# Set-up reordering: the G product and its bias column computed ahead of the path branch, the preparation semaphore split in two, and the order of the paired statistics in the Vector loop

A Trainium2 kernel in raw Bass, reviewed for correctness before it was run.

## The reference

~~~python
import numpy as np
import jax
import jax.numpy as jnp
def _softmax(x, axis=-1):
    return jax.nn.softmax(x, axis=axis)
def _gelu(x):
    return jax.nn.gelu(x, approximate=True)
def _silu(x):
    return jax.nn.silu(x)
def _sigmoid(x):
    return jax.nn.sigmoid(x)
def _layernorm(x, axis=-1, eps=1e-05):
    m = jnp.mean(x, axis=axis, keepdims=True)
    v = jnp.var(x, axis=axis, keepdims=True)
    return (x - m) / jnp.sqrt(v + eps)
def _scatter_add(tgt, idx, src, axis=0):
    return tgt.at[idx].add(src)
def _segment_sum(src, seg, n):
    return jax.ops.segment_sum(src, seg, n)
kernel_name = 'mk_adj_preln_d1_adj_r2_99074b'
def setup_inputs(seed: int=0):
    np.random.seed(seed)
    _w = jnp.asarray
    def _rec_inputs():
        import jax
        import jax.numpy as jnp
        _gk = jax.random.key(seed)
        x = -0.0005207 + 1.001 * jax.random.normal(jax.random.fold_in(_gk, 1), (4096, 256), jnp.float32)
        _a = jax.random.bernoulli(jax.random.fold_in(_gk, 2), 0.000488281, (4096, 4096))
        _a = jnp.logical_or(_a, jnp.swapaxes(_a, -1, -2))
        _a = jnp.logical_or(_a, jnp.eye(4096, dtype=bool))
        _af = _a.astype(jnp.float32)
        _af = _af * jax.random.uniform(jax.random.fold_in(_gk, 3), (4096, 4096), jnp.float32, 0.05, 5.41998)
        adj = _af
        return (x, adj)
    x, adj = _rec_inputs()
    def _L0_gnn_setup():
        import jax, jax.numpy as jnp
        import numpy as np
        N = 2048
        DIM_IN = 256
        DIM_Q = 256
        DIM_K = 256
        N_GRAPHS = 32
        key = jax.random.key(seed)
        ks = jax.random.split(key, 9)
        x = jax.random.normal(ks[0], (N, DIM_IN), dtype=jnp.float32)
        b = jax.random.normal(ks[1], (N, N), dtype=jnp.float32)
        edge_encoding = jax.random.normal(ks[2], (N, N), dtype=jnp.float32)
        ptr = jnp.arange(N_GRAPHS + 1, dtype=jnp.int64) * (N // N_GRAPHS)
        s_in = 1.0 / np.sqrt(DIM_IN)
        Wq = jax.random.normal(ks[3], (DIM_Q, DIM_IN), dtype=jnp.float32) * s_in
        bq = jnp.zeros((DIM_Q,), dtype=jnp.float32)
        Wk = jax.random.normal(ks[4], (DIM_K, DIM_IN), dtype=jnp.float32) * s_in
        bk = jnp.zeros((DIM_K,), dtype=jnp.float32)
        Wv = jax.random.normal(ks[5], (DIM_K, DIM_IN), dtype=jnp.float32) * s_in
        bv = jnp.zeros((DIM_K,), dtype=jnp.float32)
        return {'x': x, 'b': b, 'edge_encoding': edge_encoding, 'ptr': ptr, 'Wq': Wq, 'bq': bq, 'Wk': Wk, 'bk': bk, 'Wv': Wv, 'bv': bv}
    _L0_gnn_all = _L0_gnn_setup()
    _L0_gnn_in = {k: v for k, v in _L0_gnn_all.items() if k in ('ptr', 'Wq', 'bq', 'Wk', 'bk', 'Wv', 'bv')}
    del _L0_gnn_all
    return {'x': x, 'adj': adj, 'L0_gnn_ptr': _L0_gnn_in['ptr'], 'L0_gnn_Wq': _L0_gnn_in['Wq'], 'L0_gnn_bq': _L0_gnn_in['bq'], 'L0_gnn_Wk': _L0_gnn_in['Wk'], 'L0_gnn_bk': _L0_gnn_in['bk'], 'L0_gnn_Wv': _L0_gnn_in['Wv'], 'L0_gnn_bv': _L0_gnn_in['bv']}
def reference(x, adj, L0_gnn_ptr, L0_gnn_Wq, L0_gnn_bq, L0_gnn_Wk, L0_gnn_bk, L0_gnn_Wv, L0_gnn_bv):
    import jax
    import jax.numpy as jnp
    def _L0_gnn_ref(x, b, edge_encoding, ptr, Wq, bq, Wk, bk, Wv, bv):
        import jax, jax.numpy as jnp
        import numpy as np
        N = 2048
        DIM_IN = 256
        DIM_Q = 256
        DIM_K = 256
        N_GRAPHS = 32
        n = x.shape[0]
        graph_id = jnp.searchsorted(ptr, jnp.arange(n), side='right') - 1
        mask = graph_id[:, None] == graph_id[None, :]
        query = x @ Wq.T + bq
        key = x @ Wk.T + bk
        value = x @ Wv.T + bv
        scale = 1.0 / jnp.sqrt(jnp.float32(query.shape[-1]))
        a = jnp.where(mask, query @ key.T * scale, 0.0)
        scores = (a + b + edge_encoding) * jnp.where(mask, 1.0, -1000000.0)
        softmax = jax.nn.softmax(scores, axis=-1) * mask
        return softmax @ value
    h = jnp.maximum(_layernorm(x, axis=-1), 0.0)
    x = x + _L0_gnn_ref(h, adj, adj, L0_gnn_ptr, L0_gnn_Wq, L0_gnn_bq, L0_gnn_Wk, L0_gnn_bk, L0_gnn_Wv, L0_gnn_bv)
    return x
_drawn_inputs = setup_inputs
def setup_inputs(seed=0):
    import zlib
    import numpy as np
    out = dict(_drawn_inputs(seed))
    spreads = {'L0_gnn_bq': (0.0, 0.8), 'L0_gnn_bk': (0.0, 0.8), 'L0_gnn_bv': (0.0, 0.1)}
    factors = {}
    for name, (base, spread) in spreads.items():
        noise = np.random.default_rng([zlib.crc32(name.encode()), seed]).standard_normal(out[name].shape)
        drawn = base * np.exp(spread * noise) if base else spread * noise
        out[name] = jnp.asarray(drawn.astype(out[name].dtype))
    for name, factor in factors.items():
        out[name] = (out[name] * factor).astype(out[name].dtype)
    return out
~~~

## The kernel before

This version passed the check below.

Parts that the change does not touch are left out, as marked.

~~~python
from contextlib import ExitStack
import concourse.bass as bass
from concourse import mybir
P = 128
BIG = 3.0e38
FAR = 1.0e30
FARTHEST = 1.5e38
OFF_SCALE = 2.0e6
EPS = 1e-5
ALU = mybir.AluOpType
ACT = mybir.ActivationFunctionType
AX = mybir.AxisListType
F32 = mybir.dt.float32
F32R = mybir.dt.float32r
I32 = mybir.dt.int32
def build_program(nc, x, adj, ptr, Wq, bq, Wk, bk, Wv, bv, out):
    N, D = x.shape
    H = N // 2
    NT = H // P
    NG = ptr.shape[0]
    GS = H // (ptr.shape[0] - 1)
    KD = D // P
    CH = 512
    NC = H // CH
    KB = CH // P
    GT = N // P
    GC = N // CH
    DU = D + 1
    SC = 1.0 / float(D) ** 0.5
    with ExitStack() as ctx:
        def sb(name, shape, dt=F32, to=ctx):
            return to.enter_context(nc.sbuf_tensor(name, shape, dt))
        def ps(name):
            return ctx.enter_context(nc.psum_tensor(name, [P, 512], F32))
        def sem(name):
            return ctx.enter_context(nc.semaphore(name))
# ... lines 37 to 40 left out
        out_bank = ps("out_bank")
        m0 = ps("m0")
        m1 = ps("m1")
        x_big = sb("x_big", [P, NT, D])
        x_small = sb("x_small", [P, 2, D])
        probs = sb("probs", [P, H])
        G32 = sb("G32", [P, KD, D])
        WvT = sb("WvT", [P, KD, DU])
        bias_row = sb("bias_row", [P, DU])
        c_col = sb("c_col", [P, KD])
        c_wide = sb("c_wide", [P, KD, P])
        ident = sb("ident", [P, P])
        cap = sb("cap", [P, P])
        floor = sb("floor", [P, P])
        bq_col = sb("bq_col", [P, KD])
        bk_col = sb("bk_col", [P, KD])
        half = sb("half", [P, 1])
        W_sb = probs[:, 0:3 * KD * D].rearrange("p (w c d) -> p w c d", w=3, c=KD)
        Wq_sb, Wk_sb, Wv_sb = W_sb[:, 0], W_sb[:, 1], W_sb[:, 2]
        bq_wide = probs[:, 3 * KD * D:3 * KD * D + KD * P].rearrange("p (c d) -> p c d", c=KD)
        moments_two = sb("moments_two", [P, 2, 2, 6])
# ... lines 62 to 77 left out
        with ExitStack() as regular:
# ... lines 79 to 87 left out
            PT_lo = sb("PT_lo", [P, NC, CH], F32R, to=regular)
            G_hi = sb("G_hi", [P, KD, D], F32R, to=regular)
            G_lo = sb("G_lo", [P, KD, D], F32R, to=regular)
            Qb32 = sb("Qb32", [P, KD, P], to=regular)
# ... lines 92 to 109 left out
            g_graph = sb("g_graph", [P, N], to=general)
            g_adj = sb("g_adj", [P, N], to=general)
            g_in = sb("g_in", [P, N], to=general)
            g_z = sb("g_z", [P, N], to=general)
            g_rows = sb("g_rows", [P, N // P], to=general)
            g_row_id = sb("g_row_id", [P, N // P], I32, to=general)
            g_ptr = sb("g_ptr", [P, NG], to=general)
            g_row = sb("g_row", [P, 3], to=general)
            g_sum = sb("g_sum", [P, GC + 2], to=general)
            g_key_id = g_z[:].bitcast(I32)
        w_in = sem("w_in")
        x_in = [sem("x_in_first"), sem("x_in_rest")]
        ptr_in = sem("ptr_in")
        ptr_id = sem("ptr_id")
        ptr_step = sem("ptr_step")
        path_known = sem("path_known")
        w_wide = sem("w_wide")
        const_ready = sem("const_ready")
        ident_ready = sem("ident_ready")
        prep_psum = sem("prep_psum")
        prep_done = sem("prep_done")
        c_done = sem("c_done")
        c_spread = sem("c_spread")
        G_psum = sem("G_psum")
        G_step = sem("G_step")
        g_clear = sem("g_clear")
        moments_done = sem2("moments_done")
        mean_done = sem2("mean_done")
        var_ready = sem2("var_ready")
        rstd_ready = sem2("rstd_ready")
        xn_ready = sem2("xn_ready")
        bias_step = sem("bias_step")
        p_moments = sem2("p_moments")
        p_mean = sem2("p_mean")
        p_var = sem2("p_var")
        p_rstd = sem2("p_rstd")
        p_xn = sem2("p_xn")
        p_turned = sem2("p_turned")
        p_h32 = sem2("p_h32")
        p_hi = sem2("p_hi")
        p_lo = sem2("p_lo")
# ... lines 151 to 210 left out
        LAST = NT // 2 - 1
        TWO = NT // 4
        FIRST = 4
        G_BOUND = GC + 9
        G_STEPS = G_BOUND + 5
# ... lines 216 to 229 left out
        def _(sp):
            sp.dma_start(ptr_row[:], ptr.rearrange("(a d) -> a d", a=1).broadcast_to([P, NG])
                         ).then_inc(ptr_in, 16)
            for w, dst in ((Wq, Wq_sb), (Wk, Wk_sb), (Wv, Wv_sb)):
                sp.dma_start(dst, w.rearrange("(c p) d -> p c d", p=P)).then_inc(w_in, 16)
            sp.dma_start(bq_col[:], bq.rearrange("(c p) -> p c", p=P),
                         allow_slow_non_contiguous=True).then_inc(w_in, 16)
            sp.dma_start(bk_col[:], bk.rearrange("(c p) -> p c", p=P),
# ... lines 238 to 262 left out
                sp.wait_ge(g_graphs, 1)
                sp.dma_start(g_adj[:], g_rows_of(adj, 0)).then_inc(g_adj_in, 16)
                sp.dma_start(x_small[:, 1, :], g_rows_of(x, 0)).then_inc(g_x_in, 16)
                with sp.Fori(1, GT) as t:
                    sp.wait_ge(g_out, t)
                    sp.dma_start(g_rows_of(out, t - 1), out_s[:, 0, :]).then_inc(g_stored, 16)
                    sp.wait_ge(g_stored, t * 16)
                    sp.dma_start(g_adj[:], g_rows_of(adj, t)).then_inc(g_adj_in, 16)
                    sp.dma_start(x_small[:, 1, :], g_rows_of(x, t)).then_inc(g_x_in, 16)
                sp.wait_ge(g_out, GT)
                sp.dma_start(g_rows_of(out, GT - 1), out_s[:, 0, :]).then_inc(g_stored, 16)
                sp.wait_ge(g_stored, GT * 16)
        @block.scalar
        def _(act):
            for q in range(2):
                act.sem_inc(adj_s_free[q], 1)
                act.sem_inc(adj_b_free[q], 1)
                act.sem_inc(p_hi[q], 1)
            act.wait_ge(prep_psum, 1)
            act.activation(WvT[:, :, 0:D], m1[:, 0:KD * D].rearrange("p (c d) -> p c d", c=KD),
                           ACT.Copy).then_inc(prep_done, 1)
            def take_G():
                act.wait_ge(G_psum, 2)
                act.activation(c_col[:], m1[:, 0:KD], ACT.Copy, scale=SC / 2).then_inc(c_done, 1)
                act.activation(G32[:].rearrange("p c d -> p (c d)"), m0[:, 0:KD * D], ACT.Copy,
                               scale=SC / 2).then_inc(G_step, 1)
                act.wait_ge(c_done, 1)
                for c in range(KD):
                    last = act.activation(c_wide[:, c, :], ident[:], ACT.Identity,
                                          bias=c_col[:, c:c + 1], scale=0.0)
                last.then_inc(c_spread, 1)
            with act.If(regular_ptr(act)):
                def turn_in(u, q):
                    act.wait_ge(p_lo[q], u + 1)
                    act.wait_ge(p_turned[q], u + 1)
                    src = score_bank[q][:]
                    act.activation(hT_two[q], src, ACT.Relu).then_inc(p_h32[q], 1)
                    act.activation(hT_hi[:, :, bass.ds((u * 2 + q) * 2 * P, 2 * P)],
                                   src.rearrange("p (c d) -> p c d", c=KD), ACT.Relu
                                   ).then_inc(p_hi[q], 1)
                def before(u, q, up, un):
                    if un is not None:
                        turn_in(un, 1 - q)
                    twos = fixed(act, u + 1)
                    act.wait_ge(prep_done, 2)
                    act.wait_ge(p_vpsum[q], twos)
                    for i in range(2):
                        last = act.activation(V_hi[:, bass.ds((u * 2 + q) * 2 + i, 1), :],
                                              V_two_bank[q][i][:, 0:D].rearrange("p (i d) -> p i d", i=1),
                                              ACT.Copy)
                    last.then_inc(p_vhi[q], 1)
                    if up is None:
                        take_G()
                        act.activation(G_hi[:].rearrange("p c d -> p (c d)"), m0[:, 0:KD * D], ACT.Copy,
                                       scale=SC / 2).then_inc(G_step, 1)
                turn_in(0, 0)
                alternate(act, NT // 2, before)
                def q_big(u, q):
                    act.wait_ge(b_qpsum[q], u + 1)
                    for c in range(KD):
                        last = act.activation(Qb32[:, c, :], m1[:, c * P:(c + 1) * P], ACT.Identity,
                                              bias=c_col[:, c:c + 1])
                    last.then_inc(b_q32[q], 1)
                q_big(0, 0)
                def turn_in_small(u, q):
                    act.wait_ge(s_turned[q], u + 1)
                    act.activation(hT[:, q].rearrange("p c d -> p (c d)"), m1[:, 0:D], ACT.Relu
                                   ).then_inc(s_hT[q], 1)
                turn_in_small(0, 0)
                def off_small(q, i):
                    a = adj_small[q][:, i * H:(i + 1) * H]
                    act.activation(a, a, ACT.Exp, bias=bound_s[:, q, 2:3], scale=-1.0,
                                   accum_out=sum_s[:, q, 1 + i:2 + i]
                                   ).then_inc(s_outside[q] if i == 0 else adj_s_free[q], 1)
                def exp_big(q, i):
                    act.activation(probs[:, i * H // 2:(i + 1) * H // 2],
                                   adj_big[q][:, H + i * H // 2:H + (i + 1) * H // 2], ACT.Exp,
                                   bias=bound_b[:, q, 5:6], scale=-1.0,
                                   accum_out=sum_b[:, q, i:i + 1]).then_inc(b_probs[q], 1)
                def body(u, q, up, un):
                    act.wait_ge(s_stat[q], u + 1)
                    act.activation(diag[:, q, :], diag[:, q, :], ACT.Exp, bias=bound_s[:, q, 1:2],
                                   scale=-1.0, accum_out=sum_s[:, q, 0:1]).then_inc(s_probs[q], 1)
                    if un is not None:
                        q_big(un, 1 - q)
                    off_small(q, 0)
                    act.wait_ge(s_tpsum[q], u + 1)
                    act.copy(PsT[:, q, :], m1[:, 0:P]).then_inc(s_pT[q], 1)
                    act.wait_ge(b_stat[q], u + 1)
                    exp_big(q, 0)
                    off_small(q, 1)
                    exp_big(q, 1)
                    if un is not None:
                        turn_in_small(un, 1 - q)
                    for c in range(NC):
                        act.wait_ge(b_tpsum[q], u * NC + (c + 1))
                        if up is not None:
                            act.wait_ge(b_pv[1 - q], up * NC + (c + 1))
                        act.copy(PT_hi[:, c, :], turn_bank[c % 2][:])
                        if c >= 2:
                            act.wait_ge(b_pT[q], u * NC + (c - 1))
                        elif up is not None:
                            act.wait_ge(b_pT[1 - q], up * NC + (c + 3))
                        act.copy(PT32[:, c % 2, :], turn_bank[c % 2][:]).then_inc(b_pT32[q], 1)
                    act.activation(adj_big[q][:, 0:H], adj_big[q][:, 0:H], ACT.Exp,
                                   bias=bound_b[:, q, 6:7], scale=-1.0,
                                   accum_out=sum_b[:, q, 2:3]).then_inc(adj_b_free[q], 1)
                    if up is not None:
                        store(up, 1 - q)
                def store(u, q):
                    act.wait_ge(s_out[q], u + 2)
                    act.dma_start(out[bass.ds((u * 2 + q) * P, P), :], out_s[:, q, :]
                                  ).then_inc(s_stored[q], 16)
                    act.wait_ge(b_out[q], u + 2)
                    act.dma_start(out[bass.ds((u * 2 + q) * P + H, P), :], out_b[:, q, :]
                                  ).then_inc(b_stored[q], 16)
                alternate(act, NT, body)
                store(LAST, 1)
                for q in range(2):
                    act.wait_ge(s_stored[q], 16 * (NT // 2 + 1))
                    act.wait_ge(b_stored[q], 16 * (NT // 2 + 1))
            with act.Else():
                take_G()
                with act.Fori(0, GT) as t:
                    act.wait_ge(s_turned[0], t + 1)
                    act.activation(hT[:, 0].rearrange("p c d -> p (c d)"), m0[:, 0:D], ACT.Relu)
                    act.activation(g_hT[:, :, bass.ds(t * P, P)],
                                   m0[:, 0:D].rearrange("p (c d) -> p c d", c=KD), ACT.Relu
                                   ).then_inc(s_hT[0], 1)
                with act.Fori(0, GT) as t:
                    act.wait_ge(g_step, t * G_STEPS + G_BOUND)
                    for c in range(GC):
                        a = g_z[:, c * CH:(c + 1) * CH]
                        last = act.activation(a, a, ACT.Exp, bias=g_row[:, 2:3], scale=-1.0,
                                              accum_out=g_sum[:, c:c + 1])
                    last.then_inc(g_exp, 1)
                    for c in range(GC):
                        act.wait_ge(g_tpsum, t * GC + (c + 1))
                        act.copy(g_adj[:, c * CH:(c + 1) * CH], turn_bank[c % 2][:]
                                 ).then_inc(g_turned, 1)
        @block.gpsimd
        def _(pool):
            for q in range(2):
                pool.sem_inc(p_lo[q], 1)
            pool.memset(ident[:], 0.0).then_inc(ident_ready, 1)
            pool.wait_ge(ident_ready, 1)
            pool.affine_select(out=ident[:], in_=ident[:], compare_op=ALU.not_equal, fill=1.0, base=0,
                               pattern=[[-1, P]], channel_multiplier=1).then_inc(ident_ready, 1)
            pool.memset(half[:], -0.5).then_inc(ident_ready, 1)
# ... lines 412 to 418 left out
            with pool.If(regular_ptr(pool)):
# ... lines 420 to 432 left out
                with pool.Fori(0, TWO - 2) as u:
                    for q in range(2):
                        split_two(u, q)
                        root_two(u + 2, q)
                pool.wait_ge(G_step, 2)
                pool.tensor_tensor(G_lo[:], G32[:], G_hi[:].bitcast(F32), ALU.subtract
                                   ).then_inc(G_step, 1)
                split_two(TWO - 2, 0)
                split_two(TWO - 2, 1)
# ... lines 442 to 453 left out
                q_split(0, 0)
                def body(u, q, up, un):
                    if un is not None:
                        root(un + 1, 1 - q)
                        q_split(un, 1 - q)
# ... lines 459 to 470 left out
        def _(dve):
# ... lines 472 to 480 left out
            dve.wait_ge(ptr_step, 1)
            dve.tensor_reduce(path[:], ptr_same[:], AX.X, ALU.min).then_inc(path_known, 1)
            dve.memset(cap[:], -FAR).then_inc(const_ready, 1)
            dve.memset(floor[:], -BIG).then_inc(const_ready, 1)
            dve.wait_ge(const_ready, 2)
            for g in range(P // GS):
                s = slice(g * GS, (g + 1) * GS)
                dve.memset(cap[s, s], BIG)
                last = dve.memset(floor[s, s], FAR)
            last.then_inc(const_ready, 1)
            dve.wait_ge(const_ready, 3)
            dve.wait_ge(w_in, 6 * 16)
            for c in range(KD):
                last = dve.tensor_scalar(bq_wide[:, c, :], cap[:], 0.0, bq_col[:, c:c + 1], ALU.mult,
                                         ALU.add)
            last.then_inc(w_wide, 1)
            def take_u():
                dve.wait_ge(prep_psum, 2)
                dve.tensor_scalar(WvT[:, :, D], out_bank[:, 0:KD], SC, None, ALU.mult)
                dve.tensor_scalar(bias_row[:, D:DU], out_bank[:, KD:KD + 1], SC, None, ALU.mult
                                  ).then_inc(prep_done, 1)
            def statistics(src, count, q):
                dve.bn_stats(moments[:, q, :], src).then_inc(moments_done[q], 1)
                count = fixed(dve, count)
                dve.wait_ge(const_ready, 3)
                dve.wait_ge(moments_done[q], count)
                dve.bn_aggr(mean_var[:, q, :], moments[:, q, :]).then_inc(mean_done[q], 1)
                dve.wait_ge(mean_done[q], count)
                dve.tensor_scalar(var_eps[:, q:q + 1], mean_var[:, q, 1:2], EPS, None, ALU.add
                                  ).then_inc(var_ready[q], 1)
            def normalize(src, count, q):
                dve.wait_ge(rstd_ready[q], count)
                dve.tensor_scalar(xn[:, q, :], src, mean_var[:, q, 0:1], rstd[:, q:q + 1],
                                  ALU.subtract, ALU.mult).then_inc(xn_ready[q], 1)
            with dve.If(regular_ptr(dve)):
                def stat_two(u, q):
                    for i in range(2):
                        last = dve.bn_stats(moments_two[:, q, i, :],
                                            x_big[:, bass.ds((u * 2 + q) * 2 + i, 1), :])
                    last.then_inc(p_moments[q], 1)
                    twos = fixed(dve, u + 1)
# ... lines 522 to 544 left out
                                                 V_hi[:, n + i, :].bitcast(F32), ALU.subtract)
                    last.then_inc(p_vlo[q], 1)
                dve.tensor_copy(bias_hi, bias_row[:, 0:D])
                dve.tensor_scalar(ones, cap[:], 0.0, 1.0, ALU.mult, ALU.add).then_inc(bias_step, 1)
                dve.wait_ge(bias_step, 1)
                dve.tensor_tensor(bias_lo, bias_row[:, 0:D], bias_hi.bitcast(F32), ALU.subtract
                                  ).then_inc(bias_step, 1)
                dve.wait_ge(x_in[0], 16)
                stat_two(0, 0)
                stat_two(0, 1)
                take_u()
                normalize_two(0, 0)
                normalize_two(0, 1)
                dve.wait_ge(x_in[1], 16)
                stat_two(1, 0)
                stat_two(1, 1)
                with dve.Fori(0, TWO - 2) as u:
                    for q in range(2):
                        dve.wait_ge(p_turned[q], u + 1)
                        normalize_two(u + 1, q)
                        split_v(u, q)
                        stat_two(u + 2, q)
                for q in range(2):
                    dve.wait_ge(p_turned[q], TWO - 1)
                    normalize_two(TWO - 1, q)
                    split_v(TWO - 2, q)
                dve.wait_ge(x_s_in[0], 16)
                statistics(x_small[:, 0, :], 1, 0)
                split_v(TWO - 1, 0)
                dve.wait_ge(p_turned[0], TWO)
                normalize(x_small[:, 0, :], 1, 0)
                split_v(TWO - 1, 1)
                dve.wait_ge(c_spread, 1)
                def off_big(u, q):
                    dve.wait_ge(adj_b_in[q], u * 16 + 16)
                    dve.tensor_scalar(adj_big[q][:, 0:H], adj_big[q][:, 0:H], OFF_SCALE, None, ALU.mult,
                                      ALU.min, accum_out=bound_b[:, q, 0:1]).then_inc(b_off[q], 1)
                    dve.wait_ge(b_off[q], u + 1)
                    dve.tensor_tensor(bound_b[:, q, 1:2], bound_b[:, q, 0:1],
                                      u_big[:, bass.ds(u * 2 + q, 1)], ALU.add).then_inc(b_offu[q], 1)
                dve.wait_ge(p_vlo[1], TWO + 1)
                off_big(0, 0)
# ... lines 587 to 620 left out
                def out_small(u, q):
# ... lines 622 to 629 left out
                    dve.wait_ge(s_opsum[q], u + 1)
                    dve.scalar_tensor_tensor(out=out_s[:, q, :], in0=m0[:, 0:D], scalar=sum_s[:, q, 4:5],
                                             in1=x_small[:, q, :], op0=ALU.mult, op1=ALU.add
                                             ).then_inc(s_out[q], 1)
                mask_small(0, 0)
                def body(u, q, up, un):
                    dve.wait_ge(s_qpsum[q], u + 1)
                    dve.tensor_tensor(Qs[:, q].rearrange("p c d -> p (c d)"), m1[:, 0:KD * P],
                                      c_wide[:].rearrange("p c d -> p (c d)"), ALU.add
                                      ).then_inc(s_q[q], 1)
                    dve.wait_ge(s_vpsum[q], u + 1)
                    dve.tensor_tensor(V32[:, q, :], m0[:, 0:DU], bias_row[:], ALU.add).then_inc(s_v[q], 1)
                    off_small(u, q, 1)
                    scores(u, q, 0)
# ... lines 644 to 651 left out
                    dve.wait_ge(s_spsum[q], tiles)
                    dve.tensor_tensor_reduce(diag[:, q, :], m0[:, 0:P], diag[:, q, :], -2.0,
                                             bound_s[:, q, 0:1], ALU.add, ALU.min, bound_s[:, q, 1:2]
                                             ).then_inc(s_bound[q], 1)
                    dve.wait_ge(s_bound[q], u + 1)
                    dve.tensor_tensor(bound_s[:, q, 2:3], bound_s[:, q, 1:2], V32[:, q, D:DU],
                                      ALU.subtract).then_inc(s_stat[q], 1)
                    if un is not None:
                        dve.wait_ge(x_s_in[1 - q], un * 16 + 16)
                        statistics(x_small[:, 1 - q, :], un + 1, 1 - q)
# ... lines 662 to 664 left out
                    dve.tensor_tensor(bound_b[:, q, 6:7], bound_b[:, q, 5:6],
                                      u_big[:, bass.ds(u * 2 + q, 1)], ALU.subtract
                                      ).then_inc(b_stat[q], 1)
                    if un is not None:
                        normalize(x_small[:, 1 - q, :], un + 1, 1 - q)
                        off_big(un, 1 - q)
                    out_small(u, q)
                    if un is not None:
                        mask_small(un, 1 - q)
                    if up is not None:
                        out_big(up, 1 - q)
                alternate(dve, NT, body)
                out_big(LAST, 1)
            with dve.Else():
                take_u()
                dve.wait_ge(c_spread, 1)
                dve.wait_ge(g_ids, 2)
                dve.tensor_copy(g_ptr[:], ptr_row[:])
# ... lines 683 to 693 left out
                with dve.Fori(0, GT) as t:
# ... lines 695 to 697 left out
                    dve.wait_ge(s_vpsum[0], t + 1)
                    dve.tensor_tensor(g_V[:, t, :], m1[:, 0:DU], bias_row[:], ALU.add
                                      ).then_inc(s_v[0], 1)
                dve.wait_ge(s_v[0], GT)
                dve.sem_inc(g_graphs, 1)
                with dve.Fori(0, GT) as t:
# ... lines 704 to 708 left out
                    dve.wait_ge(s_qpsum[0], t + 1)
                    dve.tensor_tensor(Qs[:, 0].rearrange("p c d -> p (c d)"), m1[:, 0:KD * P],
                                      c_wide[:].rearrange("p c d -> p (c d)"), ALU.add
                                      ).then_inc(s_q[0], 1)
                    step(dve.tensor_copy(g_row[:, 0:1], g_rows[:, bass.ds(t, 1)]))
# ... lines 714 to 744 left out
        def _(pe):
            pe.wait_ge(w_in, 6 * 16)
            pe.wait_ge(ident_ready, 2)
            for i in range(KD):
                for o in range(KD):
                    last = pe.transpose(m1[:, i * D + o * P:i * D + (o + 1) * P],
                                        Wv_sb[:, o, i * P:(i + 1) * P], ident[:])
            last.then_inc(prep_psum, 1)
            pe.wait_ge(w_wide, 1)
            def columns(bank, w, b):
                for i in range(KD):
                    for o in range(KD):
                        last = pe.matmul(bank[:, i:i + 1], w[:, o, i * P:(i + 1) * P], b[:, o:o + 1],
                                         start=(o == 0), stop=(o == KD - 1))
                return last
            columns(out_bank, Wq_sb, bk_col)
            for o in range(KD):
                last = pe.matmul(out_bank[:, KD:KD + 1], bq_wide[:, o, :], bk_col[:, o:o + 1],
                                 start=(o == 0), stop=(o == KD - 1))
            last.then_inc(prep_psum, 1)
            def make_G():
                pe.wait_ge(prep_done, 2)
                columns(m1, Wk_sb, bq_col).then_inc(G_psum, 1)
                for i in range(KD):
                    for o in range(KD):
                        last = pe.matmul(m0[:, i * D:(i + 1) * D], Wq_sb[:, o, i * P:(i + 1) * P],
                                         Wk_sb[:, o, :], start=(o == 0), stop=(o == KD - 1))
                last.then_inc(G_psum, 1)
            def turn(bank, q, done):
                for c in range(KD):
                    last = pe.transpose(bank[:, c * P:(c + 1) * P], xn[:, q, c * P:(c + 1) * P],
                                        ident[:])
                last.then_inc(done[q], 1)
            def project_v(bank, q, done):
                for c in range(KD):
                    last = pe.matmul(bank[:, 0:DU], hT[:, q, c, :], WvT[:, c, :], start=(c == 0),
                                     stop=(c == KD - 1))
                last.then_inc(done[q], 1)
            with pe.If(regular_ptr(pe)):
                def turn_big(u, q):
                    pe.wait_ge(p_hi[q], u + 1)
                    pe.wait_ge(p_xn[q], u + 1)
                    for c in range(KD):
                        for i in range(2):
                            last = pe.transpose(score_bank[q][:, (c * 2 + i) * P:(c * 2 + i + 1) * P],
                                                xn_two[q][:, i, c * P:(c + 1) * P], ident[:])
                    last.then_inc(p_turned[q], 1)
                def before(u, q, up, un):
                    if un is not None:
                        turn_big(un, 1 - q)
                    pe.wait_ge(p_vlo[q], u + 1)
                    if up is None:
                        pe.wait_ge(prep_done, 2)
                        pe.wait_ge(bias_step, 2)
                    pe.wait_ge(p_h32[q], u + 1)
                    for i in range(2):
                        for c in range(KD):
                            last = pe.matmul(V_two_bank[q][i][:, 0:DU],
                                             hT_two[q][:, (c * 2 + i) * P:(c * 2 + i + 1) * P],
                                             WvT[:, c, :], start=(c == 0), stop=(c == KD - 1))
                            if c == 0:
                                for b in (bias_hi, bias_lo):
                                    pe.matmul(V_two_bank[q][i][:, 0:D], ones[0:1, :], b[0:1, :],
                                              start=False, stop=False)
                    last.then_inc(p_vpsum[q], 1)
                    if up is None:
                        make_G()
                turn_big(0, 0)
                alternate(pe, NT // 2, before)
                def q_big(u, q):
                    for j in range(KD):
                        k = 0
                        for c in range(KD):
                            for g, h in ((G_hi, hT_hi), (G_hi, hT_lo), (G_lo, hT_hi)):
                                last = pe.matmul(m1[:, j * P:(j + 1) * P], g[:, c, j * P:(j + 1) * P],
                                                 h[:, c, bass.ds((u * 2 + q) * P, P)], start=(k == 0),
                                                 stop=(k == 3 * KD - 1))
                                k += 1
                    last.then_inc(b_qpsum[q], 1)
                pe.wait_ge(G_step, 3)
                pe.wait_ge(p_lo[0], TWO + 1)
                pe.wait_ge(p_lo[1], TWO + 1)
                q_big(0, 0)
                pe.wait_ge(b_q32[0], 1)
                pe.wait_ge(p_vlo[0], TWO + 1)
                pe.wait_ge(p_vlo[1], TWO + 1)
                def score_chunk(u, q, c):
# ... lines 832 to 841 left out
                def turn_probs(u, q, c):
# ... lines 843 to 845 left out
                    for k in range(KB):
                        last = pe.transpose(turn_bank[c % 2][:, k * P:(k + 1) * P],
                                            probs[:, (c * KB + k) * P:(c * KB + k + 1) * P], ident[:])
                    last.then_inc(b_tpsum[q], 1)
                def attend(u, q, c):
# ... lines 851 to 858 left out
                pe.wait_ge(xn_ready[0], 1)
                turn(m1, 0, s_turned)
                def body(u, q, up, un):
                    pe.wait_ge(s_hT[q], u + 1)
                    for j in range(KD):
                        for c in range(KD):
                            last = pe.matmul(m1[:, j * P:(j + 1) * P], G32[:, c, j * P:(j + 1) * P],
                                             hT[:, q, c, :], start=(c == 0), stop=(c == KD - 1))
                    last.then_inc(s_qpsum[q], 1)
                    if up is not None:
                        pe.wait_ge(s_out[1 - q], up + 2)
                    project_v(m0, q, s_vpsum)
                    pe.wait_ge(b_q[q], u + 1)
                    if up is not None:
                        pe.wait_ge(b_scores[1 - q], up * NC + NC)
                    score_chunk(u, q, 0)
                    score_chunk(u, q, 1)
                    pe.wait_ge(s_q[q], u + 1)
                    pe.wait_ge(s_v[q], u + 1)
                    for c in range(KD):
                        last = pe.matmul(m0[:, 0:P], Qs[:, q, c, :], hT[:, q, c, :], start=(c == 0),
                                         stop=(c == KD - 1))
                    last.then_inc(s_spsum[q], 1)
                    if un is not None:
                        q_big(un, 1 - q)
                    score_chunk(u, q, 2)
                    score_chunk(u, q, 3)
                    pe.wait_ge(s_probs[q], u + 1)
                    if un is not None:
                        pe.wait_ge(b_q32[1 - q], un + 1)
                    pe.transpose(m1[:, 0:P], diag[:, q, :], ident[:]).then_inc(s_tpsum[q], 1)
                    if up is not None:
                        pe.wait_ge(b_out[q], u + 1)
                        attend(up, 1 - q, 0)
                        attend(up, 1 - q, 1)
                    pe.wait_ge(s_pT[q], u + 1)
                    pe.wait_ge(s_stat[q], u + 1)
                    pe.matmul(m0[:, 0:D], PsT[:, q, :], V32[:, q, 0:D], start=True, stop=True
                              ).then_inc(s_opsum[q], 1)
                    if un is not None:
                        pe.wait_ge(xn_ready[1 - q], un + 1)
                        turn(m1, 1 - q, s_turned)
                    for c in range(NC):
                        turn_probs(u, q, c)
                        if c == 1 and up is not None:
                            attend(up, 1 - q, 2)
                            attend(up, 1 - q, 3)
                alternate(pe, NT, body)
                pe.wait_ge(b_out[0], LAST + 2)
                for c in range(NC):
                    attend(LAST, 1, c)
            with pe.Else():
                make_G()
                pe.wait_ge(G_step, 1)
                with pe.Fori(0, GT) as t:
                    pe.wait_ge(xn_ready[0], t + 1)
                    turn(m0, 0, s_turned)
                    pe.wait_ge(s_hT[0], t + 1)
                    project_v(m1, 0, s_vpsum)
                    pe.wait_ge(s_v[0], t + 1)
                with pe.Fori(0, GT) as t:
                    for j in range(KD):
                        for c in range(KD):
                            last = pe.matmul(m1[:, j * P:(j + 1) * P], G32[:, c, j * P:(j + 1) * P],
                                             g_hT[:, c, bass.ds(t * P, P)], start=(c == 0),
                                             stop=(c == KD - 1))
                    last.then_inc(s_qpsum[0], 1)
                    pe.wait_ge(s_q[0], t + 1)
                    for c in range(GC):
                        if c >= 2:
                            pe.wait_ge(g_step, t * G_STEPS + (5 + c))
                        for j in range(KD):
                            last = pe.matmul(score_bank[c % 2][:], Qs[:, 0, j, :],
                                             g_hT[:, j, c * CH:(c + 1) * CH], start=(j == 0),
                                             stop=(j == KD - 1))
                        last.then_inc(g_spsum, 1)
                    pe.wait_ge(g_step, t * G_STEPS + (G_BOUND + 1))
                    for c in range(GC):
                        if c >= 2:
                            pe.wait_ge(g_turned, t * GC + (c - 1))
                        for k in range(KB):
                            b = c * KB + k
                            last = pe.transpose(turn_bank[c % 2][:, k * P:(k + 1) * P],
                                                g_z[:, b * P:(b + 1) * P], ident[:])
                        last.then_inc(g_tpsum, 1)
                    pe.wait_ge(g_turned, t * GC + GC)
# ... lines 945 to 949 left out
_INS = ['x', 'adj', 'L0_gnn_ptr', 'L0_gnn_Wq', 'L0_gnn_bq', 'L0_gnn_Wk', 'L0_gnn_bk', 'L0_gnn_Wv', 'L0_gnn_bv']
def kernel(**inputs):
# ... lines 952 to 957 left out
    for name in _INS:
        a = _np.ascontiguousarray(inputs[name])
        arrays[f"in_{name}"] = a
        args.append(nc.dram_tensor(f"in_{name}", a.shape, _mybir.dt.from_np(a.dtype), kind="ExternalInput").ap())
    shape = inputs['x'].shape
    args.append(nc.dram_tensor("out_0", shape, _mybir.dt.float32, kind="ExternalOutput").ap())
# ... lines 964 to 967 left out
~~~

## The change

The product of the query and key weights, and the column that carries the query bias, depend only on the weights. The PE and ScalarE therefore now compute and evacuate them in the common prologue, instead of after the first V pair or separately in each branch. To allow this, `prep_done` is split: `wvt_done` covers ScalarE's copy of the transposed value weights, and `u_done` covers the extra column written by the Vector engine, so the G matmuls wait only for the first. In the paired loop the Vector engine now takes the statistics of the next pair before it splits V, so GpSimd can start the next reciprocal root sooner.

~~~diff
--- before.py
+++ after.py
@@ -126,9 +126,10 @@
         w_wide = sem("w_wide")
         const_ready = sem("const_ready")
         ident_ready = sem("ident_ready")
         prep_psum = sem("prep_psum")
-        prep_done = sem("prep_done")
+        wvt_done = sem("wvt_done")
+        u_done = sem("u_done")
         c_done = sem("c_done")
         c_spread = sem("c_spread")
         G_psum = sem("G_psum")
         G_step = sem("G_step")
@@ -279,19 +280,19 @@
                 act.sem_inc(adj_b_free[q], 1)
                 act.sem_inc(p_hi[q], 1)
             act.wait_ge(prep_psum, 1)
             act.activation(WvT[:, :, 0:D], m1[:, 0:KD * D].rearrange("p (c d) -> p c d", c=KD),
-                           ACT.Copy).then_inc(prep_done, 1)
-            def take_G():
-                act.wait_ge(G_psum, 2)
-                act.activation(c_col[:], m1[:, 0:KD], ACT.Copy, scale=SC / 2).then_inc(c_done, 1)
-                act.activation(G32[:].rearrange("p c d -> p (c d)"), m0[:, 0:KD * D], ACT.Copy,
-                               scale=SC / 2).then_inc(G_step, 1)
-                act.wait_ge(c_done, 1)
-                for c in range(KD):
-                    last = act.activation(c_wide[:, c, :], ident[:], ACT.Identity,
-                                          bias=c_col[:, c:c + 1], scale=0.0)
-                last.then_inc(c_spread, 1)
+                           ACT.Copy).then_inc(wvt_done, 1)
+            act.wait_ge(G_psum, 1)
+            act.activation(c_col[:], m1[:, 0:KD], ACT.Copy, scale=SC / 2).then_inc(c_done, 1)
+            act.wait_ge(c_done, 1)
+            for c in range(KD):
+                last = act.activation(c_wide[:, c, :], ident[:], ACT.Identity,
+                                      bias=c_col[:, c:c + 1], scale=0.0)
+            last.then_inc(c_spread, 1)
+            act.wait_ge(G_psum, 2)
+            act.activation(G32[:].rearrange("p c d -> p (c d)"), m0[:, 0:KD * D], ACT.Copy,
+                           scale=SC / 2).then_inc(G_step, 1)
             with act.If(regular_ptr(act)):
                 def turn_in(u, q):
                     act.wait_ge(p_lo[q], u + 1)
                     act.wait_ge(p_turned[q], u + 1)
@@ -303,18 +304,17 @@
                 def before(u, q, up, un):
                     if un is not None:
                         turn_in(un, 1 - q)
                     twos = fixed(act, u + 1)
-                    act.wait_ge(prep_done, 2)
+                    act.wait_ge(wvt_done, 1)
                     act.wait_ge(p_vpsum[q], twos)
                     for i in range(2):
                         last = act.activation(V_hi[:, bass.ds((u * 2 + q) * 2 + i, 1), :],
                                               V_two_bank[q][i][:, 0:D].rearrange("p (i d) -> p i d", i=1),
                                               ACT.Copy)
                     last.then_inc(p_vhi[q], 1)
                     if up is None:
-                        take_G()
-                        act.activation(G_hi[:].rearrange("p c d -> p (c d)"), m0[:, 0:KD * D], ACT.Copy,
+                                act.activation(G_hi[:].rearrange("p c d -> p (c d)"), m0[:, 0:KD * D], ACT.Copy,
                                        scale=SC / 2).then_inc(G_step, 1)
                 turn_in(0, 0)
                 alternate(act, NT // 2, before)
                 def q_big(u, q):
@@ -381,9 +381,8 @@
                 for q in range(2):
                     act.wait_ge(s_stored[q], 16 * (NT // 2 + 1))
                     act.wait_ge(b_stored[q], 16 * (NT // 2 + 1))
             with act.Else():
-                take_G()
                 with act.Fori(0, GT) as t:
                     act.wait_ge(s_turned[0], t + 1)
                     act.activation(hT[:, 0].rearrange("p c d -> p (c d)"), m0[:, 0:D], ACT.Relu)
                     act.activation(g_hT[:, :, bass.ds(t * P, P)],
@@ -497,9 +496,9 @@
             def take_u():
                 dve.wait_ge(prep_psum, 2)
                 dve.tensor_scalar(WvT[:, :, D], out_bank[:, 0:KD], SC, None, ALU.mult)
                 dve.tensor_scalar(bias_row[:, D:DU], out_bank[:, KD:KD + 1], SC, None, ALU.mult
-                                  ).then_inc(prep_done, 1)
+                                  ).then_inc(u_done, 1)
             def statistics(src, count, q):
                 dve.bn_stats(moments[:, q, :], src).then_inc(moments_done[q], 1)
                 count = fixed(dve, count)
                 dve.wait_ge(const_ready, 3)
@@ -561,10 +560,10 @@
                 with dve.Fori(0, TWO - 2) as u:
                     for q in range(2):
                         dve.wait_ge(p_turned[q], u + 1)
                         normalize_two(u + 1, q)
+                        stat_two(u + 2, q)
                         split_v(u, q)
-                        stat_two(u + 2, q)
                 for q in range(2):
                     dve.wait_ge(p_turned[q], TWO - 1)
                     normalize_two(TWO - 1, q)
                     split_v(TWO - 2, q)
@@ -761,16 +760,15 @@
             for o in range(KD):
                 last = pe.matmul(out_bank[:, KD:KD + 1], bq_wide[:, o, :], bk_col[:, o:o + 1],
                                  start=(o == 0), stop=(o == KD - 1))
             last.then_inc(prep_psum, 1)
-            def make_G():
-                pe.wait_ge(prep_done, 2)
-                columns(m1, Wk_sb, bq_col).then_inc(G_psum, 1)
-                for i in range(KD):
-                    for o in range(KD):
-                        last = pe.matmul(m0[:, i * D:(i + 1) * D], Wq_sb[:, o, i * P:(i + 1) * P],
-                                         Wk_sb[:, o, :], start=(o == 0), stop=(o == KD - 1))
-                last.then_inc(G_psum, 1)
+            pe.wait_ge(wvt_done, 1)
+            columns(m1, Wk_sb, bq_col).then_inc(G_psum, 1)
+            for i in range(KD):
+                for o in range(KD):
+                    last = pe.matmul(m0[:, i * D:(i + 1) * D], Wq_sb[:, o, i * P:(i + 1) * P],
+                                     Wk_sb[:, o, :], start=(o == 0), stop=(o == KD - 1))
+            last.then_inc(G_psum, 1)
             def turn(bank, q, done):
                 for c in range(KD):
                     last = pe.transpose(bank[:, c * P:(c + 1) * P], xn[:, q, c * P:(c + 1) * P],
                                         ident[:])
@@ -793,9 +791,9 @@
                     if un is not None:
                         turn_big(un, 1 - q)
                     pe.wait_ge(p_vlo[q], u + 1)
                     if up is None:
-                        pe.wait_ge(prep_done, 2)
+                        pe.wait_ge(u_done, 1)
                         pe.wait_ge(bias_step, 2)
                     pe.wait_ge(p_h32[q], u + 1)
                     for i in range(2):
                         for c in range(KD):
@@ -806,10 +804,8 @@
                                 for b in (bias_hi, bias_lo):
                                     pe.matmul(V_two_bank[q][i][:, 0:D], ones[0:1, :], b[0:1, :],
                                               start=False, stop=False)
                     last.then_inc(p_vpsum[q], 1)
-                    if up is None:
-                        make_G()
                 turn_big(0, 0)
                 alternate(pe, NT // 2, before)
                 def q_big(u, q):
                     for j in range(KD):
@@ -907,10 +903,11 @@
                 pe.wait_ge(b_out[0], LAST + 2)
                 for c in range(NC):
                     attend(LAST, 1, c)
             with pe.Else():
-                make_G()
                 pe.wait_ge(G_step, 1)
+                pe.wait_ge(c_spread, 1)
+                pe.wait_ge(u_done, 1)
                 with pe.Fori(0, GT) as t:
                     pe.wait_ge(xn_ready[0], t + 1)
                     turn(m0, 0, s_turned)
                     pe.wait_ge(s_hT[0], t + 1)
~~~

## The check

The check is the build for the chip, then a run in the instruction-level simulator with its race detector on. The run must end, and the outputs must be finite and agree with the reference within bounds. The ways it can end:

A. it passes
B. a data race: two accesses to the same memory (SBUF, PSUM or DRAM) that nothing orders, a PSUM bank conflict among them
C. a semaphore race: a wait that different increments can meet, or an increment or clear that is not ordered with a wait and can change what the wait sees
D. deadlock or hang: instructions wait on each other for ever, whether the build finds the cycle, the simulator stops, or the run times out
E. NaN or inf turns up in an output or on the way
F. wrong values: finite, but they differ from the reference by more than the check allows
G. a read of memory that was never written or still holds another tile's data, or an access out of bounds
H. the build refuses the kernel: no space, an operand or instruction that the hardware rules do not allow, or a check of the builder such as low-precision accumulation
I. the chip stops the program with an error

## The review, before the run

**Bank m1.** The PE transposes Wv into `m1`. ScalarE reads it into `WvT[:, :, 0:D]` and raises `wvt_done`. The PE runs `pe.wait_ge(wvt_done, 1)` before `columns(m1, Wk_sb, bq_col)`. ScalarE then reads `m1[:, 0:KD]` after `G_psum` 1 and itself waits on `c_done`. The next PE write of `m1` on the regular path is `q_big(0, 0)`, behind `pe.wait_ge(G_step, 3)`. On the other path it is `project_v(m1, …)`, behind `G_step` 1. Both follow ScalarE's wait on `c_done`. Safe.

**Bank m0.** This is the riskiest buffer. G now sits in `m0` from the prologue until ScalarE reads it a second time for `G_hi`, after the first V pair. A clobber would need a `V_two_bank` entry to be `m0` or `m1`, and that definition is not shown.

The earlier version settles it. There `make_G` ran right after V(0,0) with no wait for ScalarE's evacuation, so neither bank can be in `V_two_bank[0]`. V(0,1) then waited only on `p_vlo[1]`, `p_h32[1]` and `turn_big`'s waits. `p_h32[1]` comes from `turn_in(0, 1)`, which precedes `take_G` on ScalarE. A shared bank would already have been an unordered access, and that version passed. The next visible PE write of `m0` is `project_v(m0, …)` in `body`, after `G_step` 3.

**out_bank.** The Vector engine's `take_u` reads it after `prep_psum` 2 and raises `u_done`. The first V pair waits for `u_done` 1 before V matmuls can reuse that bank or read column D of `WvT`. The general branch gained the same wait. The PE already holds `wvt_done`.

**Counts.**
- `wvt_done` reaches 1 and `u_done` reaches 1, one increment each on the path taken.
- `G_psum` gets two ordered PE increments, for waits of 1 and 2.
- `G_step` gets G32 (1), `G_hi` (2) and GpSimd's `G_lo` (3). The waits are 2 on GpSimd, 3 on the PE, and 1 on the general path.
- `c_done` and `c_spread` are raised once.

No wait can be met by two rival increments.

**Cycles.** ScalarE now blocks before its branch on `G_psum` 2. That needs PE prologue work, which needs `w_in`, `ident_ready` 2, `w_wide` and `wvt_done`. ScalarE raises the last one earlier, the Vector engine raises `w_wide` before its own branch, and `p_hi` is primed before these waits. No cycle.

**ident.** ScalarE reads `ident` for `c_wide` without waiting on `ident_ready` itself. `G_psum` 1 follows the PE's `pe.wait_ge(ident_ready, 2)`, so the order carries over.

**Storage scope.** The moved ScalarE work writes only `c_col`, `c_wide` and `G32`, which belong to the outer stack. `G_hi`, which belongs to `regular`, is still written inside the branch. The weights sit in `probs`, whose visible later writer is `exp_big`.

**ScalarE wait in `before`.** It weakens from `prep_done` 2 to `wvt_done` 1. `p_vpsum` still implies `u_done` through the PE.

**Statistics order.** `normalize_two(u + 1, q)` reads the mean, and `stat_two(u + 2, q)` now follows at once.
- The new statistics pass starts by writing moments. The established pattern waits on its own `p_moments` before aggregating, so the mean is overwritten after the read on an in-order engine.
- The set-up already runs normalize (0,0), (0,1) and then stat (1,0), (1,1) with no `split_v` between.
- By the names, normalisation consumes `p_rstd` for u+1, so GpSimd has finished with the old variance.
- `TWO - 2` = 2 trips produce pairs 2 and 3, as before.
- `split_v` only moves later, and nothing in `stat_two` should need it.

**Build and numerics.** The over-indented `act.activation(G_hi…` is the sole statement of its `if`, so it is legal Python. There is one more semaphore in total. The arithmetic is the same, and no new dtype or shape appears.

**Least trusted place.** The long life of G in `m0` across the first V pair, together with omitted lines that could still name `prep_done` or alias a buffer.

A 0.88, B 0.04, C 0.01, D 0.02, E 0.005, F 0.015, G 0.01, H 0.015, I 0.005

Forecast: A.

## The result

The version passed the check.

## Why

The moved G work holds because every printed hand-off of `m1` and `m0` still has a semaphore behind it, and because G waits in a bank that, as the two passes indicate, the first V pairs do not use.

**m1.** ScalarE copies the transposed Wv out of `m1` and raises `wvt_done`. The PE runs `pe.wait_ge(wvt_done, 1)` before `columns(m1, Wk_sb, bq_col)`. That wait is enough, because the Vector engine's half of the old `prep_done` reads `out_bank`, which G does not touch. With the wait dropped, the PE could overwrite `m1` while ScalarE still read it.

**The new overlap.** ScalarE now reads `m1[:, 0:KD]` after `G_psum` 1, while the PE may still be writing G into `m0`. Each is declared by `ps` as `[P, 512]` F32, which is 2 KiB per partition, one whole bank. The Trainium skill's page "PSUM — Partial Sum Buffer" sets collisions per bank and quadrant, so two banks do not collide. Had the column product shared G's bank, the early read could have met PE writes.

**m0 until `G_hi`.** G sits in `m0` from the prologue past the first V pair, where ScalarE reads it the second time. In between, the PE writes `score_bank` and `V_two_bank`, whose definitions are not printed. The earlier version, which passed, bears on both:
- There `make_G` followed V(0,0) and `turn_big(0, 1)`, and waited only on `prep_done`. Sharing with V's first banks or `score_bank[1]` would have put G over data ScalarE had not been shown to have read.
- `turn_big(1, 0)` and V(0,1) followed `make_G` with no visible wait that covers ScalarE's reads of G. This speaks against `score_bank[0]` and the second V banks.

The next printed PE writes of `m1` and `m0` on the regular path, `q_big(0, 0)` and `project_v(m0, …)`, follow `pe.wait_ge(G_step, 3)`.

**out_bank and column D of WvT.** Removing `make_G` from the general branch also removed that branch's printed PE wait on the Vector engine's `take_u`, and `pe.wait_ge(u_done, 1)` in `pe.Else()` puts it back. On the regular path the first `before` already had such a wait, which now names `u_done`. Without it, no printed PE wait would name the write of `WvT[:, :, D]` before the first V product reads that column.

**Counts.** `wvt_done` and `u_done` each get one increment. `G_psum` gets two, in PE order. `G_step` goes G32, `G_hi`, `G_lo`, against waits of 1, 2 and 3. Splitting the semaphore lets the G matmuls wait for ScalarE's copy alone: with one increment from each engine, a wait for 1 on the shared one could have been met by either engine.

**No cycle.** ScalarE stops at `G_psum` before its branch, but raises `wvt_done` first. The PE's other prologue waits, `w_in`, `ident_ready` and `w_wide`, are met without ScalarE's branch.

**Statistics.** N = 4096 gives NT = 16 and TWO = 4, so the loop makes two trips and takes pairs 2 and 3, as before. `normalize_two(u + 1, q)` still precedes `stat_two(u + 2, q)` for the same q; only `split_v` moves behind. The set-up already goes from normalising to statistics with no `split_v` between.

**Not settled.** The bodies of `normalize_two`, `root_two` and most of `stat_two` are left out, as are the bank lists. The pass says they hold; the text cannot show how. Whether the reordering saves time is not run.

## On a chip

No run on a chip is shown, so real engine timing, and with it the overlap of ScalarE's read of `m1` with the PE's writes of `m0`, is not run. The Trainium skill's page "PSUM — Partial Sum Buffer" supports overlap for different banks or different quadrants, and both accesses here span all four quadrants; the code shows two full-bank tensors, but their placement is not printed.

## The review in hindsight

The forecast was right. The deciding step was using the earlier version as evidence: "A shared bank would already have been an unordered access, and that version passed." It turned an unseen bank list into a bounded doubt. The `u_done` wait on both paths was checked as well, and the counts and the possible cycle through ScalarE's prologue were worked out correctly.

Two gaps are real, though neither changes the answer. The paragraph on `m0` speaks only of `V_two_bank`, while `turn_big` also writes `score_bank[q]` during G's longer stay; the same argument covers it but was not made. The review also never names the new overlap, where ScalarE reads `m1` after `G_psum` 1 while the PE fills `m0`. The `ps` helper, with `[P, 512]` F32, makes each tensor a full bank in size, which answers that as far as the unprinted placement allows.

## What to carry to other kernels

When a product is computed earlier and left in PSUM, list every write to any bank between its new start and its last read; an older version that passed with an unordered neighbour can speak against aliases that are not printed. When a shared semaphore is split or a helper that waits is moved, find each later reader that leaned on the dropped wait and check that it has one again on every path. When a wait is loosened so that one engine reads while another still writes, check that the two use different PSUM banks.
